# A change to a kernel

A Trainium2 kernel in raw Bass. Each change is traced through the code before it is run; then its result is given, and at the end why.

## The inputs

From the reference program:

~~~python
kernel_name = 'mk_conv_attn_hybrid_d4_conv_nchw512_r4_16571d'
~~~

The reference program's inputs, by name, type and shape:

~~~text
x: float32 [16, 128, 16, 16]
L0_conv_memory: float32 [256, 128]
L1_conv_w1: float32 [384, 128]
L1_conv_b1: float32 [384]
L1_conv_wa: float32 [128, 128]
L1_conv_ba: float32 [128]
L1_conv_wb: float32 [384, 128]
L1_conv_bb: float32 [384]
L1_conv_w2: float32 [128, 128]
L1_conv_b2: float32 [128]
L2_attn_wq: float32 [128, 128]
L2_attn_wk: float32 [128, 128]
L2_attn_wv: float32 [128, 128]
L2_attn_wo: float32 [128, 16]
L2_ffn_gate_w: float32 [16, 128]
L2_ffn_wg: float32 [16, 512, 128]
L2_ffn_wu: float32 [16, 512, 128]
L2_ffn_wd: float32 [16, 128, 512]
L2_ffn_swg: float32 [256, 128]
L2_ffn_swu: float32 [256, 128]
L2_ffn_swd: float32 [128, 256]
L3_attn_w_qkv: float32 [384, 128]
L3_attn_w_out: float32 [128, 128]
L3_ffn_W_router: float32 [128, 8]
L3_ffn_W1: float32 [8, 128, 512]
L3_ffn_b1: float32 [8, 512]
L3_ffn_W2: float32 [8, 512, 128]
L3_ffn_b2: float32 [8, 128]
~~~

## The kernel

This version passes the check below. Parts that the changes do not touch are left out, as marked.

~~~python
from contextlib import ExitStack
import concourse.bass as bass
from concourse import mybir
import numpy as np
F32 = mybir.dt.float32
BF16 = mybir.dt.bfloat16
I32 = mybir.dt.int32
U32 = mybir.dt.uint32
ALU = mybir.AluOpType
ACT = mybir.ActivationFunctionType
AX = mybir.AxisListType
P = 128
C = 128
B, HH, WW = 16, 16, 16
T = HH * WW
NT = B * T // P
MEM = 256
NH, HD = 8, 16
# ... lines 19 to 27 left out
    def sb(self, name, shape, dt=F32):
        return self.ctx.enter_context(self.nc.sbuf_tensor(name, shape, dt))
    def ps(self, name, shape, dt=F32):
        return self.ctx.enter_context(self.nc.psum_tensor(name, shape, dt))
    def sem(self, name):
        self.sems.append(self.nc.alloc_semaphore(name))
        return self.sems[-1]
# ... lines 35 to 63 left out
def prepare_and_first_norm(nc, top, x, memory, keep):
    with ExitStack() as ctx:
# ... lines 66 to 86 left out
        def _(pool):
# ... lines 88 to 91 left out
            pool.affine_select(out=keep.ident[:], in_=keep.ident[:], compare_op=ALU.not_equal, fill=1.0,
                               base=0, pattern=[[-1, P]], channel_multiplier=1).then_inc(const_ready, 1)
            v = keep.group4[:].rearrange("p (g k) -> p g k", k=4)
            pool.affine_select(out=v, in_=v, compare_op=ALU.is_ge, fill=0.0,
                               base=0, pattern=[[-4, 32], [0, 4]], channel_multiplier=1).then_inc(const_ready, 1)
            pool.wait_ge(const_ready, 5)
            pool.affine_select(out=v, in_=v, compare_op=ALU.is_ge, fill=0.0,
                               base=3, pattern=[[4, 32], [0, 4]], channel_multiplier=-1).then_inc(const_ready, 1)
# ... lines 100 to 105 left out
        def _(dve):
            dve.wait_ge(mem_in, 16)
            for m in range(2):
                dve.tensor_tensor_reduce(mem_sq[:, m, :], mem_rows[:, m, :], mem_rows[:, m, :], 1.0, 0.0,
                                         ALU.mult, ALU.add, mem_norm[:, m:m + 1]).then_inc(mem_len, 1)
# ... lines 111 to 113 left out
            dve.reciprocal(mem_norm[:, 2:4], mem_norm[:, 0:2]).then_inc(mem_len, 1)
            dve.wait_ge(mem_len, 5)
            for m in range(2):
                dve.tensor_scalar(mem_rows[:, m, :], mem_rows[:, m, :], mem_norm[:, 2 + m:3 + m], None,
                                  ALU.mult).then_inc(mem_step, 1)
# ... lines 119 to 137 left out
        self.both = s.sb(name + "_both", [P, 2, B])
# ... lines 139 to 148 left out
def norm_vector(dve, g, keep, eps=1e-5):
# ... lines 150 to 153 left out
    dve.tensor_tensor(g.sq[:], mean, mean, ALU.mult).then_inc(g.channel, 1)
# ... lines 155 to 160 left out
    dve.tensor_tensor(g.sq[:], g.group[:, 0, :], g.group[:, 0, :], ALU.mult).then_inc(g.step, 1)
    dve.wait_ge(g.step, 2)
    dve.scalar_tensor_tensor(g.gvar[:], g.group[:, 1, :], eps, g.sq[:], ALU.add, ALU.subtract).then_inc(g.step, 1)
    dve.wait_ge(g.rstd, 1)
    dve.reciprocal(keep.rstd[:], g.gstd[:]).then_inc(g.step, 1)
    dve.wait_ge(g.step, 4)
    dve.scalar_tensor_tensor(keep.shift[:], g.group[:, 0, :], -1.0, keep.rstd[:], ALU.mult, ALU.mult).then_inc(g.step, 1)
# ... lines 168 to 179 left out
def memory_lookup(nc, top, memory, xs_dram, keep):
    with ExitStack() as ctx:
# ... lines 182 to 201 left out
        peaked = s.sem("l0_peaked")
# ... lines 203 to 212 left out
        def _(act):
            def norm(b, u, early):
                if not early:
                    act.wait_ge(similar, b - 1)
                act.activation(xn[:, u].rearrange("p a b -> p (a b)"), keep.xc[:, b, :], ACT.Identity,
                               bias=keep.shift[:, bass.ds(b, 1)], scale=keep.rstd[:, bass.ds(b, 1)]).then_inc(normed, 1)
# ... lines 219 to 252 left out
        def _(pool):
# ... lines 254 to 263 left out
            pool.iota(keep.empty[:, :, C].bitcast(I32), pattern=[[P, SLOTS // P]], base=TOPK * B * T, channel_multiplier=1).then_inc(zeroed, 1)
# ... lines 265 to 270 left out
        def _(dve):
            def peak(b, u, early):
# ... lines 273 to 276 left out
                for h in range(2):
                    dve.max(best[:, u, h, :], ps_sim[u][:, h, :]).then_inc(peaked, 1)
            def index(b, u, early):
                dve.wait_ge(peaked, 2 * b + 2)
# ... lines 281 to 286 left out
            def threshold(b, u, early):
# ... lines 288 to 290 left out
                dve.tensor_scalar(least[:, u, :], length[:, u, :], 1e-12, 0.8, ALU.max, ALU.mult).then_inc(least_ready, 1)
            def decide(b, u, early):
                dve.wait_ge(peaked, 2 * b + 2)
# ... lines 294 to 297 left out
            def mask(b, u, early):
                dve.wait_ge(hit_ready, b + 1)
                for h in range(2):
# ... lines 301 to 303 left out
                    dve.tensor_scalar(rowm[:, u, h, :], row[:, u, h, :], hit[:, u, h:h + 1], None,
                                      ALU.mult).then_inc(masked, 1)
# ... lines 306 to 311 left out
            lagged(dve, B, 2, [(6, mask), (5, decide), (3, peak), (3, index), (4, threshold), (8, add), (9, count)])
# ... lines 313 to 323 left out
def gates(nc, top, w1_rows, w1_t, b1, wa_t, ba, wb_t, bb, w2_t, b2, keep):
    with ExitStack() as ctx:
# ... lines 326 to 340 left out
        peak = s.sb("peak", [P, B])
# ... lines 342 to 361 left out
        exped = s.sem("l1_exped")
# ... lines 363 to 383 left out
        def _(act):
            with act.Fori(0, B // 2) as b:
                act.activation(pad[:, b, 1:17, 1:17], keep.xc[:, b, :].rearrange("p (h w) -> p h w", w=WW),
                               ACT.Identity, bias=keep.shift2[:, bass.ds(b, 1)],
                               scale=keep.rstd2[:, bass.ds(b, 1)]).then_inc(padded, 1)
            act.wait_ge(hid_ps, 1)
            act.activation(hidden[:], ps_hid[:, 0:B], ACT.Gelu, bias=bas[:, 0:1]).then_inc(hid_sb, 1)
            act.wait_ge(soft, 6)
            act.activation(gate[:], hat[:], ACT.Exp).then_inc(exped, 1)
        @block.vector
        def _(dve):
            with dve.Fori(B // 2, B) as b:
                dve.tensor_scalar(pad[:, b, 1:17, 1:17], keep.xc[:, b, :].rearrange("p (h w) -> p h w", w=WW),
                                  keep.rstd2[:, bass.ds(b, 1)], keep.shift2[:, bass.ds(b, 1)], ALU.mult, ALU.add).then_inc(padded_dve, 1)
# ... lines 398 to 402 left out
            for n, src in enumerate((pad[:, :, 1, 1:17], pad[:, :, 16, 1:17], pad[:, :, 1:17, 1], pad[:, :, 1:17, 16])):
                dve.tensor_reduce(edge[:, n, :], src, AX.X, ALU.add).then_inc(summed, 1)
            dve.tensor_reduce(sums[:, STAY, :], inner, AX.XY, ALU.add).then_inc(summed, 1)
            dve.wait_ge(summed, 5)
            dve.tensor_tensor(diff[:, 0, :], edge[:, 0, :], edge[:, 1, :], ALU.subtract).then_inc(summed, 1)
            dve.tensor_tensor(diff[:, 1, :], edge[:, 2, :], edge[:, 3, :], ALU.subtract).then_inc(summed, 1)
            dve.wait_ge(summed, 7)
            for n, (d, op) in enumerate(((0, ALU.add), (0, ALU.subtract), (1, ALU.add), (1, ALU.subtract))):
                dve.tensor_tensor(sums[:, n, :], sums[:, STAY, :], diff[:, d, :], op).then_inc(summed, 1)
            dve.wait_ge(w_in, 16 * 8)
            dve.tensor_reduce(bsum[:, 0:1], b1s[:], AX.X, ALU.add).then_inc(pool_sb, 1)
            dve.wait_ge(pool_sb, 1)
            dve.tensor_scalar(bsum[:, 1:2], bsum[:, 0:1], float(T), None, ALU.mult).then_inc(pool_sb, 1)
# ... lines 416 to 422 left out
            dve.tensor_tensor(peak[:], hat[:, 0, :], hat[:, 1, :], ALU.max).then_inc(soft, 1)
            dve.wait_ge(soft, 4)
            dve.tensor_tensor(peak[:], peak[:], hat[:, 2, :], ALU.max).then_inc(soft, 1)
            dve.wait_ge(soft, 5)
            dve.tensor_tensor(hat[:], hat[:], peak[:, None, :].to_broadcast([P, 3, B]), ALU.subtract).then_inc(soft, 1)
            dve.wait_ge(exped, 1)
# ... lines 429 to 432 left out
            dve.reciprocal(peak[:], total[:]).then_inc(soft, 1)
            dve.wait_ge(soft, 9)
            dve.tensor_tensor(gate[:], gate[:], peak[:, None, :].to_broadcast([P, 3, B]), ALU.mult).then_inc(soft, 1)
# ... lines 436 to 441 left out
            dve.tensor_scalar(mixed[:], gate[:, 0, :], b1s[:, 0:1], None, ALU.mult).then_inc(soft, 1)
            for k in (1, 2):
                dve.wait_ge(soft, 15 + k)
                dve.scalar_tensor_tensor(mixed[:], gate[:, k, :], b1s[:, k:k + 1], mixed[:], ALU.mult, ALU.add).then_inc(soft, 1)
# ... lines 446 to 464 left out
def shifted_convolution(nc, top, xs_dram, keep):
    with ExitStack() as ctx:
        s = Space(nc, ctx, keep.spent)
        w2g = s.sb("w2g", [P, 2, 3, C])
        both = s.sb("both", [P, 2, 5, C])
# ... lines 470 to 487 left out
        def _(dve):
            def gate(b, u, early):
                if not early:
                    dve.wait_ge(joined, b - 1)
                for k in range(3):
                    dve.tensor_scalar(w2g[:, u, k, :], keep.w2t[:], keep.gate[:, k, bass.ds(b, 1)], None,
                                      ALU.mult).then_inc(gated, 1)
# ... lines 495 to 506 left out
        def _(act):
            def copy(b, u, early):
# ... lines 509 to 511 left out
                act.activation(both[:, u, 0:4, :], ps_both[u][:, 0, :].rearrange("p (a b) -> p a b", b=C), ACT.Copy).then_inc(copied, 1)
                act.activation(both[:, u, 4, :], ps_both[u][:, 1, 0:C], ACT.Copy).then_inc(copied, 1)
            def store(b, u, early):
                act.wait_ge(turned, b + 1)
                act.activation(keep.t[:, bass.ds(2 * b, 2), :], ps_t[u][:, 0:T].rearrange("p (a b) -> p a b", b=C),
                               ACT.Copy).then_inc(stored, 1)
# ... lines 518 to 544 left out
class TokenNorm:
# ... lines 546 to 562 left out
    def finish(self, dve):
        scale, shift = (v[:, self.first:self.end] for v in (self.keep.tscale, self.keep.tshift))
        dve.wait_ge(self.rooted, 1)
        dve.reciprocal(scale, scale).then_inc(self.inverted, 1)
        dve.wait_ge(self.inverted, 1)
        dve.scalar_tensor_tensor(shift, self.mv[:, :, 0], -1.0, scale, ALU.mult, ALU.mult).then_inc(self.ready, 1)
def soft_projections(nc, top, wqkv, wo, q_dram, keep):
    NG = 3 * NH
    with ExitStack() as ctx:
# ... lines 572 to 579 left out
        peak = s.sb("r_peak", [P, 2, NG])
# ... lines 581 to 597 left out
        peaked = s.sem("r_peaked")
        centred = s.sem("r_centred")
        exped = s.sem("r_exped")
# ... lines 601 to 618 left out
        def _(pool):
# ... lines 620 to 622 left out
            pool.tensor_copy(wod[:], wos[:, None, :].to_broadcast([P, NH, HD])).then_inc(spread, 1)
            pool.wait_ge(spread, 3)
            for n, (v, pat) in enumerate(((wod[:], [0, HD]), (keep.head8[:], None))):
                more = [pat] if pat else []
                pool.affine_select(out=v, in_=v, compare_op=ALU.is_ge, fill=0.0, base=0,
                                   pattern=[[-HD, NH]] + more, channel_multiplier=1).then_inc(spread, 1)
            pool.wait_ge(spread, 5)
            for n, (v, pat) in enumerate(((wod[:], [0, HD]), (keep.head8[:], None))):
                more = [pat] if pat else []
                pool.affine_select(out=v, in_=v, compare_op=ALU.is_ge, fill=0.0, base=HD - 1,
                                   pattern=[[HD, NH]] + more, channel_multiplier=-1).then_inc(spread, 1)
            def soften(j, u, early):
# ... lines 635 to 637 left out
                pool.tensor_tensor(soft[:, u], ex[:, u], inv[:, u, :, None].to_broadcast([P, NG, HD]), ALU.mult).then_inc(softened, 1)
            lagged(pool, NT, 2, [(6, soften)])
        @block.scalar
        def _(act):
            def norm(j, u, early):
                if not early:
                    act.wait_ge(turned, j - 1)
                act.activation(xn[:, u, :], keep.t[:, j, :], ACT.Identity, bias=keep.tshift[:, bass.ds(j, 1)],
                               scale=keep.tscale[:, bass.ds(j, 1)]).then_inc(normed, 1)
            def exp(j, u, early):
                act.wait_ge(centred, j + 1)
                if not early:
                    act.wait_ge(softened, j - 1)
                act.activation(ex[:, u], e[:, u], ACT.Exp, scale=10.0).then_inc(exped, 1)
            def unpack(j, u, early):
                act.wait_ge(soft_turned, j + 1)
                act.activation(q_t[:, bass.ds(j * P, P)], ps_t[u][:, 0:P], ACT.Copy).then_inc(unpacked, 1)
                act.activation(keep.k_t[:, bass.ds(j * P, P)], ps_t[u][:, P:2 * P], ACT.Copy).then_inc(unpacked, 1)
                if not early:
                    act.wait_ge(mixed, j - 1)
                act.activation(vt[:, u, :], ps_t[u][:, 2 * P:3 * P], ACT.Copy).then_inc(unpacked, 1)
# ... lines 659 to 662 left out
        def _(dve):
# ... lines 664 to 668 left out
            def find_peak(j, u, early):
                dve.wait_ge(projected, j + 1)
                if not early:
                    dve.wait_ge(centred, j - 1)
                dve.tensor_reduce(peak[:, u, :], ps_q[u][:, 0:3 * C].rearrange("p (g d) -> p g d", d=HD),
                                  AX.X, ALU.max).then_inc(peaked, 1)
            def centre(j, u, early):
                dve.wait_ge(peaked, j + 1)
                if not early:
                    dve.wait_ge(exped, j - 1)
                dve.tensor_tensor(e[:, u], ps_q[u][:, 0:3 * C].rearrange("p (g d) -> p g d", d=HD),
                                  peak[:, u, :, None].to_broadcast([P, NG, HD]), ALU.subtract).then_inc(centred, 1)
            def add_up(j, u, early):
                dve.wait_ge(exped, j + 1)
                if not early:
                    dve.wait_ge(inverted, j - 1)
                dve.tensor_reduce(total[:, u, :], ex[:, u], AX.X, ALU.add).then_inc(summed, 1)
            def invert(j, u, early):
# ... lines 687 to 689 left out
                dve.reciprocal(inv[:, u, :], total[:, u, :]).then_inc(inverted, 1)
# ... lines 691 to 696 left out
            lagged(dve, NT, 2, [(6, add_up), (4, find_peak), (6, invert), (4, centre), (10, v_out), (2, x_out)])
        @block.tensor
        def _(pe):
# ... lines 700 to 704 left out
            def project(j, u, early):
                pe.wait_ge(xt_ready, j + 1)
                if not early:
                    pe.wait_ge(centred, j - 1)
# ... lines 709 to 711 left out
                if not early:
                    pe.wait_ge(unpacked, 3 * (j - 1))
                for n in range(3):
                    last = pe.transpose(ps_t[u][:, n * P:(n + 1) * P], soft[:, u, n * NH:(n + 1) * NH, :], keep.ident[:])
                last.then_inc(soft_turned, 1)
            def mix(j, u, early):
                pe.wait_ge(unpacked, 3 * j + 3)
                if not early:
                    pe.wait_ge(v_ready, j - 1)
                pe.matmul(ps_v[u][:, 0:C], vt[:, u, :], wod[:], start=True, stop=True).then_inc(mixed, 1)
            pe.wait_ge(w_in, 32)
            pe.wait_ge(spread, 7)
            lagged(pe, NT, 2, [(9, mix), (7, turn_soft), (3, project), (1, turn)])
QUARTER = 64
GROUP = 4
# ... lines 727 to 749 stand in the diff
        ps_o = s.ps("a_ps_o", [P, 512])
        iota_ready = s.sem("a_iota_ready")
        q_loaded = [s.sem(f"a_q_loaded{i}") for i in range(4)]
        cleared = s.sem("a_cleared")
        qx_dve = s.sem("a_qx_dve")
        qx_pool = s.sem("a_qx_pool")
# ... lines 756 to 765 stand in the diff
        back_dve = s.sem("a_back_dve")
        summed = s.sem("a_summed")
        inverted = s.sem("a_inverted")
        scaled = s.sem("a_scaled")
        added = s.sem("a_added")
        counted = s.sem("a_counted")
        block = ctx.enter_context(nc.Block())
        place = [[0], [1], [2, 3], [0, 1]]
        chunks = [1, 1, 2, 2]
        units = [(None, 0, b, (0,)) for b in range(B)]
        for i in range(PER_Q):
            units += [(i, 1, b, (0,)) for b in range(B) if 14 * b // B == i]
            units += [(i, 2, b, (0, 1)) for b in range(B // 2) if 1 + 3 * b // 2 == i]
        for i in range(PER_Q):
            units += [(PER_Q + i, 2, b, (0, 1)) for b in range(B // 2, B) if 3 * (b - B // 2) // 2 == i]
            units += [(PER_Q + i, 3, b, (0,)) for b in range(B) if 3 + 11 * b // B == i]
        for i in range(PER_Q):
            units += [(2 * PER_Q + i, 3, b, (1,)) for b in range(B) if 3 + 11 * b // B == i]
# ... lines 784 to 787 left out
        def by_dve(n):
            return units[n][0] is None or units[n][0] < PER_Q
# ... lines 790 to 797 left out
        def items_before(q):
            return sum(units[n][0] is None or units[n][0] < PER_Q * q for n, _ in items)
        def score_buffer(no):
            return ps_score if no >= items_before(2) or no % 2 == 0 else ps_row[0][:, 1]
        def spread(eng, n, done):
            if n >= QX:
                eng.wait_ge(scored, item_no[n - QX, units[n - QX][3][-1]] + 1)
            eng.wait_ge(q_loaded[n % 4], 16 * (n // 4 + 1))
            eng.tensor_tensor(qx[:, n % QX], q_in[:, n % 4, :, None].to_broadcast([P, QUARTER, NH]),
                              keep.head8[:, None, :].to_broadcast([P, QUARTER, NH]), ALU.mult).then_inc(done, 1)
        back_no = {}
        for g in range(NGROUP):
            for k in range(chunks[g // PER_Q]):
                back_no[g, k] = len(back_no)
        def before(no):
            return (no + 1) // 2, no // 2
        def sums_at(g):
            q, i = divmod(g, PER_Q)
# ... lines 816 to 820 left out
        def _(pe):
            def score(n, k):
# ... lines 823 to 826 left out
                    pe.wait_ge(score_held, no)
                elif no >= 2:
                    pe.wait_ge(score_held, no - 1)
                pe.matmul(score_buffer(no)[:], keep.k_t[:, (2 * b + k) * P:(2 * b + k + 1) * P],
                          qx[:, n % QX], start=True, stop=True).then_inc(scored, 1)
            def turn_rows(g):
                q = g // PER_Q
                pe.wait_ge(score_held, items_before(q))
                if g >= 2:
                    pe.wait_ge(scanned, GROUP * (g - 1))
                for i in range(GROUP):
                    for k in range(chunks[q]):
                        at = (i * chunks[q] + k) * P
                        last = pe.transpose(ps_row[g % 2][:, at // 512, at % 512:at % 512 + P],
                                            held[place[q][k]][:, GROUP * g % QUARTER + i, :], keep.ident[:])
# ... lines 842 to 848 stand in the diff
                        a, d = before(no - 1)
                        if no % 2 == 0:
                            pe.wait_ge(back_act, a)
                        else:
                            pe.wait_ge(back_dve, d)
                    for i in range(GROUP):
                        last = pe.transpose(ps_back[no % 2][:, i * P:(i + 1) * P],
                                            z[:, g % ZR, i, k * P:(k + 1) * P], keep.ident[:])
                    last.then_inc(back_turned, 1)
            def weigh(q, m):
                n = PAIRS * q + m
                if m == 0:
                    a, d = before(back_no[PER_Q * q + PER_Q - 1, chunks[q] - 1] + 1)
                    pe.wait_ge(back_act, a)
                    pe.wait_ge(back_dve, d)
# ... lines 864 to 868 left out
                rows = slice(QUARTER * (q % 2), QUARTER * (q % 2) + QUARTER)
                for i in range(2):
                    b = 2 * m + i
                    for h in range(NH):
                        at = (NH * i + h) * (HD + 1)
                        for k in range(chunks[q]):
                            last = pe.matmul(ps_sum[rows, at:at + HD + 1], held[place[q][k]][:, :, NH * b + h],
                                             keep.vp[:, 2 * b + k, h, :], start=(k == 0), stop=(k == chunks[q] - 1))
# ... lines 877 to 880 left out
            for g in range(NGROUP):
                beside = [(n, k) for n in units_at(g) for k in units[n][3]]
                if g + 1 < NGROUP:
# ... lines 884 to 892 left out
            turn_back(NGROUP - 1)
            for q, m in last_sums:
                weigh(q, m)
        @block.scalar
        def _(act):
            def hold(n, k):
                _, q, b, _ = units[n]
                no = item_no[n, k]
                act.wait_ge(scored, no + 1)
                if q == 3:
                    act.wait_ge(summed, PAIRS * k + b // 2 + 1)
                act.activation(held[place[q][k]][:, :, NH * b:NH * b + NH],
                               score_buffer(no)[:].rearrange("p (t h) -> p t h", h=NH), ACT.Copy).then_inc(score_held, 1)
            def back(g):
                q = g // PER_Q
                for k in range(chunks[q]):
# ... lines 909 to 926 stand in the diff
                for n in units_at(g):
                    for k in units[n][3]:
                        hold(n, k)
                exp(g)
            back(NGROUP - 2)
            back(NGROUP - 1)
        @block.vector
        def _(dve):
            def scan(r):
                g, i = divmod(r, GROUP)
                nk = chunks[g // PER_Q]
                if i == 0:
                    dve.wait_ge(row_turned, g + 1)
                if r == 0:
# ... lines 941 to 971 stand in the diff
                sums = sum_buffer(q, m)[rows, 0:2 * NH * (HD + 1)].rearrange("p (i h d) -> p i h d", i=2, d=HD + 1)
                dve.wait_ge(summed, n + 1)
                dve.reciprocal(inv[rows, n % 2], sums[:, :, :, HD]).then_inc(inverted, 1)
                dve.wait_ge(inverted, n + 1)
                if n >= 2:
                    dve.wait_ge(added, n - 1)
                dve.tensor_tensor(o[rows, n % 2], sums[:, :, :, 0:HD],
                                  inv[rows, n % 2, :, :, None].to_broadcast([QUARTER, 2, NH, HD]), ALU.mult).then_inc(scaled, 1)
            def count(q, m):
                if q % 2 == 0:
                    return
                dve.wait_ge(added, PAIRS * q + m + 1)
# ... lines 984 to 989 stand in the diff
                spread(dve, n, qx_dve)
# ... lines 991 to 1001 stand in the diff
                if g >= 2:
                    back(g - 2)
                for q, m in (sums_at(g - 3) if g >= 3 else []):
                    count(q, m)
# ... lines 1006 to 1014 stand in the diff
                scale(q, m)
                if m:
                    count(q, m - 1)
            count(3, PAIRS - 1)
        @block.sync
        def _(sp):
            for n in range(U):
                _, q, b, _ = units[n]
                if n >= 4:
                    wait_spread(sp, n - 4)
                at = T * b + QUARTER * q
# ... lines 1026 to 1061 stand in the diff
                    pool.wait_ge(added, PAIRS * q + m + 1)
            for q, m in last_sums:
                add(q, m)
                pool.wait_ge(added, PAIRS * q + m + 1)
LOT = 4
HID = 512
KC = HID // P
XR = 8
class Moe:
    def __init__(self, s, name, experts, swiglu):
        self.name, self.n, self.swiglu = name, experts, swiglu
        self.tiles = (B * T * TOPK // P + experts) // 2 * 2
        self.up = [s.sb(f"{name}_up{i}", [P, experts, HID]) for i in range(2 if swiglu else 1)]
        self.down = s.sb(f"{name}_down", [P, experts, KC, C])
        if not swiglu:
# ... lines 1077 to 1080 left out
        self.of_tile = s.sb(f"{name}_of_tile", [P, self.tiles], I32)
        self.up_in = [s.sem(f"{name}_up_in{i}") for i in range(2)]
        self.down_in = s.sem(f"{name}_down_in")
def load_experts(sp, m, up, down, b1=None, b2=None):
# ... lines 1085 to 1090 left out
    if b1 is not None:
        sp.dma_start(m.b1[:], b1).then_inc(m.down_in, 16)
        sp.dma_start(m.b2[:], b2[None, :, :].to_broadcast([P, m.n, C])).then_inc(m.down_in, 16)
def route(nc, top, m, router, loads, xn, keep):
    E, N = m.n, NT * m.n
    name = m.name
    with ExitStack() as ctx:
        s = Space(nc, ctx, keep.spent)
        def sb(what, shape, dt=F32):
            return s.sb(f"{name}_{what}", shape, dt)
        def sem(what):
            return s.sem(f"{name}_{what}")
# ... lines 1103 to 1107 left out
        both = sb("both", [P, NT, E])
# ... lines 1109 to 1111 left out
        at = sb("at", [P, NT])
# ... lines 1113 to 1115 left out
        order_i = sb("order_i", [P, E], I32)
        order = sb("order", [P, E])
        number_i = sb("number_i", [P, m.tiles], I32)
        number = sb("number", [P, m.tiles])
        before = sb("before", [P, P])
        count = sb("count", [P, E])
        whole_i = sb("whole_i", [P, E], I32)
# ... lines 1123 to 1134 left out
        step, exped, ranked = sem("step"), sem("exped"), sem("ranked")
# ... lines 1136 to 1141 left out
        def _(pool):
            for k in range(TOPK):
                pool.iota(xn[k][:, :, C].bitcast(I32), pattern=[[P, NT]], base=k * B * T, channel_multiplier=1).then_inc(numbered, 1)
            pool.memset(before[:], 1.0).then_inc(const, 1)
            pool.iota(order_i[:], pattern=[[1, E]], base=-64, channel_multiplier=0).then_inc(const, 1)
            pool.iota(number_i[:], pattern=[[1, m.tiles]], base=0, channel_multiplier=0).then_inc(const, 1)
            pool.wait_ge(const, 3)
            pool.affine_select(out=before[:], in_=before[:], compare_op=ALU.is_gt, fill=0.0, base=0,
                               pattern=[[1, P]], channel_multiplier=-1).then_inc(const, 1)
# ... lines 1151 to 1157 left out
        def _(act):
            def norm(j, u, early):
                act.activation(xn[0][:, j, 0:C], keep.t[:, j, :], ACT.Identity, bias=keep.tshift[:, bass.ds(j, 1)],
                               scale=keep.tscale[:, bass.ds(j, 1)]).then_inc(normed, 1)
# ... lines 1162 to 1165 left out
            act.activation(lg[:], lg[:], ACT.Exp).then_inc(exped, 1)
# ... lines 1167 to 1193 left out
        def _(dve):
# ... lines 1195 to 1208 left out
            done = [0]
            def then(ins):
                ins.then_inc(step, 1)
                done[0] += 1
                dve.wait_ge(step, done[0])
            def over(v):
                return v[:, :, None].to_broadcast([P, NT, E])
            orders = order[:, None, :].to_broadcast([P, NT, E])
            then(dve.tensor_reduce(at[:], lg[:], AX.X, ALU.max))
            then(dve.tensor_tensor(lg[:], lg[:], over(at), ALU.subtract))
            dve.wait_ge(exped, 1)
            then(dve.tensor_reduce(at[:], lg[:], AX.X, ALU.add))
            then(dve.reciprocal(inv[:], at[:]))
            then(dve.tensor_tensor(lg[:], lg[:], over(inv), ALU.mult))
            for k in range(TOPK):
                then(dve.tensor_reduce(m.weight[:, k, :], lg[:], AX.X, ALU.max))
                then(dve.tensor_tensor(tmp[:], lg[:], over(m.weight[:, k, :]), ALU.is_equal))
                then(dve.tensor_tensor(low[:], tmp[:], orders, ALU.mult))
                then(dve.tensor_reduce(idx[:], low[:], AX.X, ALU.min))
                then(dve.tensor_tensor(pick[k][:], orders, over(idx), ALU.is_equal))
                if k == 0:
                    then(dve.scalar_tensor_tensor(lg[:], pick[0][:], -4.0, lg[:], ALU.mult, ALU.add))
            dve.tensor_tensor(both[:], pick[0][:], pick[1][:], ALU.add).then_inc(ranked, 1)
            if not m.swiglu:
                then(dve.tensor_tensor(at[:], m.weight[:, 0, :], m.weight[:, 1, :], ALU.add))
                then(dve.reciprocal(inv[:], at[:]))
                then(dve.tensor_tensor(m.weight[:], m.weight[:], inv[:, None, :].to_broadcast([P, TOPK, NT]), ALU.mult))
# ... lines 1236 to 1253 left out
            then(dve.tensor_tensor(first[:], ends[:], whole[:], ALU.subtract))
            then(dve.tensor_tensor(own[:], src[:], own[:], ALU.subtract))
            then(dve.scalar_tensor_tensor(own[:], first[:, :, None].to_broadcast([P, E, NT]), float(P), own[:], ALU.mult, ALU.add))
            then(dve.tensor_tensor(both[:], ps_in[:, 0:N].rearrange("p (j e) -> p j e", e=E),
                                   own[:].rearrange("p e j -> p j e"), ALU.add))
            for k in range(TOPK):
                then(dve.tensor_tensor(tmp[:], both[:], pick[k][:], ALU.mult))
                then(dve.tensor_reduce(slot_f[:, :, k], tmp[:], AX.X, ALU.add))
            then(dve.tensor_copy(m.slot[:], slot_f[:]))
            then(dve.tensor_tensor(passed[:], number[:, :, None].to_broadcast([P, m.tiles, E]),
                                   ends[:, None, :].to_broadcast([P, m.tiles, E]), ALU.is_ge))
            then(dve.tensor_reduce(of_f[:], passed[:], AX.X, ALU.add))
            then(dve.tensor_scalar(of_f[:], of_f[:], float(E - 1), None, ALU.min))
            then(dve.tensor_copy(m.of_tile[:], of_f[:]))
def dispatch(nc, top, m, xs_dram, xn, shared, keep):
    with ExitStack() as ctx:
# ... lines 1270 to 1306 left out
        def _(act):
            def stage(j, u, early):
                if not early:
                    act.wait_ge(turned, j - 1)
                act.activation(xs[:, u, :], xn[0][:, j, 0:C], ACT.Copy).then_inc(staged, 1)
# ... lines 1312 to 1316 left out
            def h_out(j, u, early):
# ... lines 1318 to 1320 left out
                act.activation(ht[:, u], ps_h[u][:, 0:H].rearrange("p (a b) -> p a b", b=P), ACT.Copy).then_inc(ht_ready, 1)
            lagged(act, NT, 2, [(0, stage), (4, silu), (6, h_out)])
        @block.vector
        def _(dve):
# ... lines 1325 to 1329 left out
            def multiply(j, u, early):
# ... lines 1331 to 1333 left out
                dve.tensor_tensor(hid[:, u, :], act_g[:, u, :], ps_u[u][:, H:2 * H], ALU.mult).then_inc(multiplied, 1)
# ... lines 1335 to 1368 left out
def experts(nc, top, m, xs_dram, ys_dram, keep):
    name, M = m.name, m.tiles
    with ExitStack() as ctx:
# ... lines 1372 to 1408 left out
        def _(pool):
# ... lines 1410 to 1414 left out
            def place(j, u, early):
# ... lines 1416 to 1422 left out
            else:
                weights_in(pool)
                lagged(pool, M, XR, [(0, place), (6, store)])
# ... lines 1426 to 1455 left out
        def _(act):
            def place(j, u, early):
# ... lines 1458 to 1460 left out
                act.activation(w_up[0][:, u % 2, :], m.up[0][:, e, :], ACT.Copy).then_inc(placed[0], 1)
                if again(j, 4):
                    act.wait_ge(downed, j - 3)
                act.activation(w_down[:, u % 4], m.down[:, e], ACT.Copy).then_inc(down_placed, 1)
# ... lines 1465 to 1470 left out
            lagged(act, M, XR, ([(3, silu)] if m.swiglu else []) + [(1, place)])
        @block.vector
        def _(dve):
# ... lines 1474 to 1478 left out
            def place(j, u, early):
# ... lines 1480 to 1483 left out
            def hidden(j, u, early):
# ... lines 1485 to 1489 left out
                if m.swiglu:
                    dve.tensor_tensor(ht[:, u % 2].rearrange("p a b -> p (a b)"), act_g[:, u % 2, :], ps_up[1][u % 2][:],
                                      ALU.mult).then_inc(ht_ready, 1)
# ... lines 1493 to 1506 left out
            lagged(dve, M, XR, [(5, y_out), (1, x_out)] + ([(1, place)] if m.swiglu else []) + [(3, hidden)])
def fetch(sp, ys_dram, y, n, done):
    rows = ys_dram[0:TOPK * B * T, :].rearrange("(k n i p) c -> n k p i c", k=TOPK, i=LOT, p=P)
    for k in range(TOPK):
        sp.dma_start(y[:, :, k, :], rows[n, k]).then_inc(done[k], 16)
def combine(nc, top, m, ys_dram, keep, tiles=NT, out=None):
    name = m.name
    with ExitStack() as ctx:
# ... lines 1515 to 1541 left out
        def _(dve):
            for n in range(tiles // LOT):
                for k in range(TOPK):
                    dve.wait_ge(fetched[n % 4][k], 16 * (n // 4 + 1))
                    for i in range(LOT):
# ... lines 1547 to 1549 left out
                        dve.scalar_tensor_tensor(keep.t[:, j, :], y[:, n % 4, i, k, :], m.weight[:, k, j:j + 1],
                                                 keep.t[:, j, :], ALU.mult, ALU.add).then_inc(added, 1)
# ... lines 1552 to 1568 left out
        def _(act):
            def copy(b, u, early):
# ... lines 1571 to 1573 left out
                act.activation(image[:, u, :], ps_t[u][:, 0:T], ACT.Copy).then_inc(copied, 1)
            in_turn(act, B, 4, copy)
UN = 6
def timetable(eng, parts):
# ... lines 1578 to 1580 left out
    def step(base, u, static):
        for lag, each, body in parts:
            ahead, i = divmod(u - lag, UN)
# ... lines 1584 to 1588 left out
            else:
                body(base + ahead, i, ahead % 2, False)
# ... lines 1591 to 1599 left out
def causal_attention(nc, top, wqk, wv, wout, m, ys_dram, keep):
    with ExitStack() as ctx:
# ... lines 1602 to 1613 left out
        peak = s.sb("c_peak", [P, 2, 4])
# ... lines 1615 to 1617 left out
        on = s.sb("c_on", [P, 2, 2 * NH, HD])
# ... lines 1619 to 1625 left out
        (w_in, const, normed, turned, xt_ready, qk_done, v_done, qk_out, v_out, kx_ready, scored, peaked, centred,
         exped, e_turned, back_act, back_dve, weighed, inverted, o_ready, o_turned, ot_ready, y_done, added) = (
            s.sem("c_" + x) for x in ("w_in", "const", "normed", "turned", "xt_ready", "qk_done", "v_done", "qk_out",
                                      "v_out", "kx_ready", "scored", "peaked", "centred", "exped", "e_turned",
                                      "back_act", "back_dve", "weighed", "inverted", "o_ready", "o_turned",
# ... lines 1631 to 1652 left out
        def _(pool):
# ... lines 1654 to 1657 left out
            pool.affine_select(out=mask[:, 0, :].rearrange("p (a b) -> p a b", b=P), in_=mask[:, 0, :].rearrange("p (a b) -> p a b", b=P),
                               compare_op=ALU.is_ge, fill=-1e30, base=0, pattern=[[0, 4], [-1, P]],
                               channel_multiplier=1).then_inc(const, 1)
            pool.affine_select(out=mask[:, 1, :].rearrange("p (a b) -> p a b", b=T), in_=mask[:, 1, :].rearrange("p (a b) -> p a b", b=T),
                               compare_op=ALU.is_ge, fill=-1e30, base=P, pattern=[[0, 2], [-1, T]],
                               channel_multiplier=1).then_inc(const, 1)
            def spread(b, i, u, early):
# ... lines 1665 to 1667 left out
                pool.tensor_tensor(kx[:, u], k_[:, u, None, :].to_broadcast([P, NH, T]),
                                   keep.head8[:, :, None].to_broadcast([P, NH, T]), ALU.mult).then_inc(kx_ready, 1)
            timetable(pool, [(4, False, spread)])
        @block.scalar
        def _(act):
            def norm(b, i, u, early):
# ... lines 1674 to 1677 left out
                for h in range(2):
                    j = 2 * b + h
                    act.activation(xn[:, u, h, :], keep.t[:, j, :], ACT.Identity, bias=keep.tshift[:, bass.ds(j, 1)],
                                   scale=keep.tscale[:, bass.ds(j, 1)]).then_inc(normed, 1)
            def qk(b, i, u, early):
# ... lines 1683 to 1686 left out
                act.activation(q[:, u, :], ps_qk[:, 0:T], ACT.Copy).then_inc(qk_out, 1)
                act.activation(k_[:, u, :], ps_qk[:, T:2 * T], ACT.Copy).then_inc(qk_out, 1)
            def exp(b, i, u, early):
                act.wait_ge(centred, UN * b + i + 1)
                act.activation(e[:, i % 3, :], e[:, i % 3, :], ACT.Exp, scale=float(HD) ** -0.5).then_inc(exped, 1)
            def back(b, i, u, early):
                if i % 2 == 0:
# ... lines 1694 to 1698 left out
                    act.activation(pt[:, 0, :], ps_t[0][:], ACT.Copy).then_inc(back_act, 1)
            def ot_out(b, i, u, early):
# ... lines 1701 to 1703 left out
                act.activation(ot[:, u].rearrange("p a b -> p (a b)"), ps_x[:, 0:T], ACT.Copy).then_inc(ot_ready, 1)
# ... lines 1705 to 1711 left out
        def _(dve):
# ... lines 1713 to 1723 left out
            def centre(b, i, u, early):
                _, _, heads, keys = unit(i)
                n = UN * b + i
                sc = ps_s[i % 2][:].rearrange("p (h s) -> p h s", s=keys)
                dve.wait_ge(scored, n + 1)
                dve.tensor_reduce(peak[:, i % 2, 0:heads], sc, AX.X, ALU.max).then_inc(peaked, 1)
                dve.wait_ge(peaked, n + 1)
                if not early or UN * b + i >= 3:
                    dve.wait_ge(e_turned, n - 2)
                dve.tensor_tensor(e[:, i % 3, :].rearrange("p (h s) -> p h s", s=keys), sc,
                                  peak[:, i % 2, 0:heads, None].to_broadcast([P, heads, keys]), ALU.subtract).then_inc(centred, 1)
            def back(b, i, u, early):
                if i % 2 == 1:
# ... lines 1737 to 1739 left out
                    dve.tensor_copy(pt[:, 1, :], ps_t[1][:]).then_inc(back_dve, 1)
            def o_norm(b, i, u, early):
                sums = ps_o[:, 0:2 * NH * (HD + 1)].rearrange("p (g d) -> p g d", d=HD + 1)
                dve.wait_ge(weighed, UN * b + UN)
                dve.reciprocal(inv[:, u, :], sums[:, :, HD]).then_inc(inverted, 1)
# ... lines 1745 to 1747 left out
                dve.tensor_tensor(on[:, u], sums[:, :, 0:HD], inv[:, u, :, None].to_broadcast([P, 2 * NH, HD]), ALU.mult).then_inc(o_ready, 1)
# ... lines 1749 to 1755 left out
            def take_late(b, i, u, early):
                n = UN * b + i if isinstance(b, int) else LATE
                if n < LATE:
                    j = EARLY + n
                    for k in range(TOPK):
# ... lines 1761 to 1763 left out
                        dve.scalar_tensor_tensor(keep.t[:, j, :], rows[:, n // LOT % 2, n % LOT, k, :], m.weight[:, k, j:j + 1],
                                                 keep.t[:, j, :], ALU.mult, ALU.add).then_inc(taken, 1)
# ... lines 1766 to 1776 left out
            timetable(dve, [(2, True, take_late), (3, True, norm_late), (17, False, o_norm), (2, False, x_out), (5, False, v), (7, True, centre), (10, True, back),
                            (19, False, add)])
        @block.tensor
        def _(pe):
# ... lines 1781 to 1803 left out
            def score(b, i, u, early):
# ... lines 1805 to 1808 left out
                if not early or UN * b + i >= 2:
                    pe.wait_ge(centred, n - 1)
# ... lines 1811 to 1813 left out
            def turn_e(b, i, u, early):
                pe.wait_ge(exped, UN * b + i + 1)
                if not early or UN * b + i >= 2:
                    pe.wait_ge(back_act if i % 2 == 0 else back_dve, 3 * b + i // 2)
# ... lines 1818 to 1820 left out
            def weigh(b, i, u, early):
                tile, h0, heads, keys = unit(i)
                pe.wait_ge(back_act if i % 2 == 0 else back_dve, 3 * b + i // 2 + 1)
                if i == 0 and (not isinstance(b, int) or b):
                    pe.wait_ge(o_ready, b)
                chunks = keys // P
                for n in range(heads):
                    h = h0 + n
                    at = (tile * NH + h) * (HD + 1)
# ... lines 1830 to 1950 left out
~~~

## The check

Each version is built for the chip and then run in the instruction-level simulator with its race detector on. The run must end, and the outputs must be finite and agree with the reference within bounds. A version can fail by a data race, a semaphore race, a deadlock, NaN or inf, wrong values, a read of memory that it has not written, or a refusal by the build. The simulator fills memory that was never written with NaN and refuses most reads of bytes that still belong to an earlier tile.

## Change 1, to the kernel above

~~~diff
--- before.py
+++ after.py
@@ -727,23 +727,28 @@
 NGROUP = T // GROUP
 PER_Q = QUARTER // GROUP
 ZR = 3
-QX = 3
+QX = 2
 PAIRS = B // 2
+YR = 2
+FAR = -30000.0
 def rosa_attention(nc, top, q_dram, keep):
     with ExitStack() as ctx:
         s = Space(nc, ctx, keep.spent)
         held = [s.sb(f"a_held{i}", [P, QUARTER, BH]) for i in range(4)]
         qx = s.sb("a_qx", [P, QX, QUARTER, NH])
         q_in = s.sb("a_q_in", [P, 4, QUARTER])
-        iota = s.sb("a_iota", [P, T])
-        prior = s.sb("a_prior", [P, 4, T])
-        y = s.sb("a_y", [P, 2, T + 1])
+        y = s.sb("a_y", [P, YR * GROUP, T + 1])
+        factor = s.sb("a_factor", [P, T + P])
         z = s.sb("a_z", [P, ZR, GROUP, T])
         peak = s.sb("a_peak", [P, 2, GROUP])
-        bias = s.sb("a_bias", [P, 2, GROUP])
+        place_of = s.sb("a_place_of", [P, 2])
         inv = s.sb("a_inv", [P, 2, 2, NH])
         o = s.sb("a_o", [P, 2, 2, NH, HD])
         iota_i = held[3][:, 0:2, :].rearrange("p a b -> p (a b)").bitcast(I32)
+        column_i = held[3][:, 2, 0:2].bitcast(I32)
+        steps = held[3][:, 4:6, :].rearrange("p a b -> p (a b)")
+        inverse = held[3][:, 8:10, :].rearrange("p a b -> p (a b)")
+        share = held[3][:, 6:8, :].rearrange("p a b -> p (a b)")
         ps_row = [s.ps(f"a_ps_row{i}", [P, 2, 512]) for i in range(2)]
         ps_back = [s.ps(f"a_ps_back{i}", [P, 512]) for i in range(2)]
         ps_score = s.ps("a_ps_score", [P, 512])
@@ -756,10 +761,12 @@
         scored = s.sem("a_scored")
         score_held = s.sem("a_score_held")
         row_turned = s.sem("a_row_turned")
-        prior_ready = s.sem("a_prior_ready")
+        share_ready = s.sem("a_share_ready")
+        share_made = s.sem("a_share_made")
+        factor_ready = s.sem("a_factor_ready")
         scanned = s.sem("a_scanned")
         peaked = s.sem("a_peaked")
-        bias_ready = s.sem("a_bias_ready")
+        centred = s.sem("a_centred")
         exped = s.sem("a_exped")
         back_turned = s.sem("a_back_turned")
         back_act = s.sem("a_back_act")
@@ -842,7 +849,7 @@
                 last.then_inc(row_turned, 1)
             def turn_back(g):
                 q = g // PER_Q
-                pe.wait_ge(exped, GROUP * (g + 1))
+                pe.wait_ge(exped, g + 1)
                 for k in range(chunks[q]):
                     no = back_no[g, k]
                     if no >= 2:
@@ -909,18 +916,20 @@
                     no = back_no[g, k]
                     if no % 2 == 0:
                         act.wait_ge(back_turned, no + 1)
-                        r = GROUP * g % QUARTER
-                        act.activation(held[place[q][k]][:, r:r + GROUP, :].rearrange("p a b -> p (a b)"),
-                                       ps_back[0][:], ACT.Copy).then_inc(back_act, 1)
+                        for i in range(GROUP):
+                            r = GROUP * g + i
+                            done = act.activation(held[place[q][k]][:, r % QUARTER, :], ps_back[0][:, i * P:(i + 1) * P],
+                                                  ACT.Copy, scale=factor[:, P * k + r:P * k + r + 1])
+                        done.then_inc(back_act, 1)
             def exp(g):
-                act.wait_ge(bias_ready, g + 1)
-                for i in range(GROUP):
-                    n = GROUP * g + i + 1
-                    act.activation(z[:, g % ZR, i, 0:n], z[:, g % ZR, i, 0:n], ACT.Exp, bias=bias[:, g % 2, i:i + 1],
-                                   scale=10.0).then_inc(exped, 1)
+                act.wait_ge(centred, g + 1)
+                wide = GROUP * (g + 1)
+                act.activation(z[:, g % ZR, :, 0:wide], z[:, g % ZR, :, 0:wide], ACT.Exp, scale=10.0).then_inc(exped, 1)
+            for k in range(2):
+                act.wait_ge(share_ready, k + 1)
+                act.activation(factor[:, T * k:T + P * k], share[:, P:] if k else steps, ACT.Exp, scale=10.0).then_inc(factor_ready, 1)
             for n in range(B):
                 hold(n, 0)
-            act.wait_ge(cleared, 3)
             for g in range(NGROUP):
                 if g >= 2:
                     back(g - 2)
@@ -941,31 +950,28 @@
                     dve.wait_ge(cleared, 3)
                 else:
                     dve.wait_ge(scanned, r)
-                if r >= 2:
-                    dve.wait_ge(peaked, r - 1)
+                if i == 0 and g >= YR:
+                    dve.wait_ge(centred, g - YR + 1)
                 at = i * nk * P
-                dve.scalar_tensor_tensor(y[:, r % 2, 1:r + 2], y[:, (r + 1) % 2, 0:r + 1], 1.0,
+                dve.scalar_tensor_tensor(y[:, r % (YR * GROUP), 1:r + 2], y[:, (r - 1) % (YR * GROUP), 0:r + 1], 1.0,
                                          ps_row[g % 2][:, at // 512, at % 512:at % 512 + r + 1],
                                          ALU.add, ALU.mult).then_inc(scanned, 1)
-            def add_prior(r):
-                g, i = divmod(r, GROUP)
-                if i == 0 and g >= ZR:
-                    dve.wait_ge(back_turned, back_no[g - ZR, chunks[(g - ZR) // PER_Q] - 1] + 1)
-                if i == 0 and g >= 2:
-                    dve.wait_ge(exped, GROUP * (g - 1))
-                dve.wait_ge(prior_ready, r + 1)
-                dve.wait_ge(scanned, r + 1)
-                dve.tensor_tensor_reduce(z[:, g % ZR, i, 0:r + 1], y[:, r % 2, 1:r + 2], prior[:, r % 4, 0:r + 1],
-                                         1.0, -3.0e38, ALU.add, ALU.max, peak[:, g % 2, i:i + 1]).then_inc(peaked, 1)
+            def top(g):
+                at = g % YR * GROUP
+                dve.wait_ge(scanned, GROUP * (g + 1))
+                dve.tensor_reduce(peak[:, g % 2, :], y[:, at:at + GROUP, 1:GROUP * (g + 1) + 1],
+                                  AX.X, ALU.max).then_inc(peaked, 1)
             def back(g):
                 q = g // PER_Q
                 for k in range(chunks[q]):
                     no = back_no[g, k]
                     if no % 2 == 1:
                         dve.wait_ge(back_turned, no + 1)
-                        r = GROUP * g % QUARTER
-                        dve.tensor_copy(held[place[q][k]][:, r:r + GROUP, :].rearrange("p a b -> p (a b)"),
-                                        ps_back[1][:]).then_inc(back_dve, 1)
+                        r = GROUP * g
+                        dve.wait_ge(factor_ready, 2)
+                        dve.tensor_tensor(held[place[q][k]][:, r % QUARTER:r % QUARTER + GROUP, :],
+                                          ps_back[1][:].rearrange("p (a b) -> p a b", b=P),
+                                          factor[:, P * k + r:P * k + r + GROUP, None].to_broadcast([P, GROUP, P]), ALU.mult).then_inc(back_dve, 1)
             def scale(q, m):
                 n = PAIRS * q + m
                 rows = slice(QUARTER * (q % 2), QUARTER * (q % 2) + QUARTER)
@@ -984,6 +990,14 @@
                 for b in (2 * m, 2 * m + 1):
                     j = 2 * b + q // 2
                     dve.bn_stats(keep.tbn[:, j, :], keep.t[:, j, :]).then_inc(counted, 1)
+            dve.wait_ge(iota_ready, 2)
+            dve.tensor_copy(share, iota_i).then_inc(share_made, 1)
+            dve.tensor_copy(place_of[:], column_i).then_inc(share_made, 1)
+            dve.wait_ge(share_made, 2)
+            dve.reciprocal(inverse, share).then_inc(share_made, 1)
+            dve.wait_ge(share_made, 3)
+            for k in range(2):
+                dve.tensor_scalar(share if k else steps, inverse, place_of[:, k:k + 1], 1.0, ALU.mult, ALU.min).then_inc(share_ready, 1)
             for n in range(B):
                 spread(dve, n, qx_dve)
             for n in units_at(0):
@@ -991,11 +1005,8 @@
             for g in range(NGROUP):
                 for i in range(GROUP):
                     scan(GROUP * g + i)
-                    if g or i:
-                        add_prior(GROUP * g + i - 1)
                     if i == 0 and g:
-                        dve.wait_ge(peaked, GROUP * g)
-                        dve.tensor_scalar(bias[:, (g - 1) % 2, :], peak[:, (g - 1) % 2, :], -10.0, None, ALU.mult).then_inc(bias_ready, 1)
+                        top(g - 1)
                     if i == 2:
                         for q, m in (sums_at(g - 1) if g else []):
                             scale(q, m)
@@ -1006,9 +1017,7 @@
                 for n in units_at(g + 1):
                     if by_dve(n):
                         spread(dve, n, qx_dve)
-            add_prior(T - 1)
-            dve.wait_ge(peaked, T)
-            dve.tensor_scalar(bias[:, (NGROUP - 1) % 2, :], peak[:, (NGROUP - 1) % 2, :], -10.0, None, ALU.mult).then_inc(bias_ready, 1)
+            top(NGROUP - 1)
             back(NGROUP - 2)
             back(NGROUP - 1)
             for q, m in last_sums:
@@ -1026,36 +1035,36 @@
                 sp.dma_start(q_in[:, n % 4, :], q_dram[:, at:at + QUARTER]).then_inc(q_loaded[n % 4], 16)
         @block.gpsimd
         def _(pool):
-            def position(r):
-                if r >= 4:
-                    pool.wait_ge(peaked, r - 3)
-                pool.tensor_scalar(prior[:, r % 4, 0:r + 1], iota[:, 0:r + 1], 1.0 / (r + 1), None, ALU.mult).then_inc(prior_ready, 1)
+            def centre(g):
+                wide = GROUP * (g + 1)
+                at = g % YR * GROUP
+                pool.wait_ge(peaked, g + 1)
+                if g >= ZR:
+                    pool.wait_ge(back_turned, back_no[g - ZR, chunks[(g - ZR) // PER_Q] - 1] + 1)
+                pool.tensor_tensor(z[:, g % ZR, :, 0:wide], y[:, at:at + GROUP, 1:wide + 1],
+                                   peak[:, g % 2, :, None].to_broadcast([P, GROUP, wide]), ALU.subtract).then_inc(centred, 1)
             def add(q, m):
                 n = PAIRS * q + m
                 rows = slice(QUARTER * (q % 2), QUARTER * (q % 2) + QUARTER)
-                pool.wait_ge(prior_ready, priors)
+                pool.wait_ge(centred, centres)
                 pool.wait_ge(qx_pool, expanded)
                 pool.wait_ge(scaled, n + 1)
                 j = 4 * m + q // 2
                 at = keep.t[rows, j:j + 3:2, :].rearrange("p i (h d) -> p i h d", d=HD)
                 pool.tensor_tensor(at, at, o[rows, n % 2], ALU.add).then_inc(added, 1)
+            pool.iota(iota_i, pattern=[[1, T]], base=1, channel_multiplier=0).then_inc(iota_ready, 1)
+            pool.iota(column_i, pattern=[[P, 2]], base=0, channel_multiplier=1).then_inc(iota_ready, 1)
+            pool.memset(y[:].rearrange("p a b -> p (a b)"), FAR).then_inc(cleared, 1)
+            pool.wait_ge(cleared, 1)
+            pool.memset(y[:, :, 0], 0.0).then_inc(cleared, 1)
             pool.memset(z[:].rearrange("p a b c -> p (a b c)"), 0.0).then_inc(cleared, 1)
-            pool.memset(y[:].rearrange("p a b -> p (a b)"), 0.0).then_inc(cleared, 1)
-            pool.iota(iota_i, pattern=[[1, T]], base=0, channel_multiplier=0).then_inc(iota_ready, 1)
-            pool.wait_ge(iota_ready, 1)
-            pool.tensor_copy(iota[:], iota_i).then_inc(iota_ready, 1)
-            pool.wait_ge(iota_ready, 2)
-            pool.memset(bias[:].rearrange("p a b -> p (a b)"), 0.0).then_inc(cleared, 1)
-            for r in range(GROUP):
-                position(r)
+            pool.wait_ge(cleared, 3)
             for g in range(NGROUP):
-                if g + 1 < NGROUP:
-                    for i in range(GROUP):
-                        position(GROUP * (g + 1) + i)
                 for n in units_at(g + 1):
                     if not by_dve(n):
                         spread(pool, n, qx_pool)
-                priors = min(GROUP * (g + 2), T)
+                centre(g)
+                centres = g + 1
                 expanded = sum(not by_dve(n) and units[n][0] <= g + 1 for n in range(U))
                 for q, m in (sums_at(g - 1) if g else []):
                     add(q, m)
~~~

### Trace

1. The hunks in order.
- Constants and buffers: `QX` 3→2; `YR = 2`, `FAR = -30000.0`. `iota`, `prior` and `bias` go. `y` becomes [P, 8, 257]; `factor` [P, 384] and `place_of` [P, 2] arrive. `column_i`, `steps`, `inverse`, `share` are views of `held[3]`.
- Semaphores: `share_ready`, `share_made`, `factor_ready`, `centred` replace `prior_ready`, `bias_ready`.
- PE: `turn_back` waits `exped` at g+1.
- ACT: `back` becomes four scaled copies out of `ps_back[0]`; `exp` is one instruction per group; a prologue fills `factor`.
- DVE: `scan` uses 8 rows of `y`; `add_prior` becomes `top`; `back` becomes a multiply; a prologue makes the shares.
- Pool: `position` becomes `centre`; the memsets and iotas change.

2. Algebra. The old value was exp(10(y + s/(r+1)) - 10·peak). The new one is exp(10(y - max y)) times `factor` = exp(10·min(s/(r+1), 1)). The two differ by a constant per row r, and `scale` divides by the summed ones column, so the result is the same. `factor` is at most e^10, about 22026, so nothing overflows.

3. Indices of `factor`. For k=0 the columns are 0..255, at r. For k=1 the group is at least 32, so r runs 128..255 and `P*k + r` runs 256..383. The prologue writes `factor[:, T*k:T + P*k]`: 0:256 from `steps`, then 256:384 from `share[:, P:]`, whose first column is r=128. `column_i` has pattern [[128, 2]] with multiplier 1, so it holds p and p+128, the position on that partition after the transpose. `iota_i` has base 1, hence r+1. All agree.

4. Prologue order. DVE waits `iota_ready` 2 and copies `share` and `place_of`. `share_made` 2 precedes the reciprocal, and `share_made` 3 precedes the writes of `steps` and `share`. ACT waits `share_ready` k+1 before each Exp. Rows 0:2, 2, 4:6, 6:8 and 8:10 of `held[3]` are disjoint. The next writer of `held[3]` is ACT's `hold` for quarter 2. It waits `scored`, which PE posts after waiting `score_held` from ACT instructions later than ACT's own reads, and it comes after `share_ready` 2, so the DVE accesses have ended. Closed.

5. Is any byte of `y` unwritten or wrong? Pool fills it with FAR, waits `cleared` 1, then zeroes column 0. r=0 reads row 7, column 0, which is 0. r=1 reads row 0, columns 0:2. r=8 rewrites row 0, columns 1:10, where columns 1:2 were used before. r=255 writes row 7, columns 1:257, inside 257. Columns past r+1 stay FAR, so after `centre` and Exp they give exp(-300000 or so) = 0. Columns of z past `wide` stay 0 from the memset, and an earlier use of the slot was narrower. DVE waits `cleared` 3 at r=0. Closed.

6. Reuse of `y` and `peak`. Group g's first scan waits `centred` at g-1, so groups 0..g-2 are centred. Group 2 overwrites rows 0..3 after `centred` 1, which is the read of group 0. `top(g)` writes `peak[:, g % 2]` after those scans, hence after `centre(g-2)`. `top` waits `scanned` 4(g+1), and Pool waits `peaked` g+1. Closed by `dve.wait_ge(centred, g - YR + 1)`.

7. Reuse of z. `centre(3)` waits `back_turned` for group 0's last chunk, so PE has read slot 0. ACT waits `centred` g+1, and PE waits `exped` g+1 with one increment per group. The final value is 64 on both. The removed `act.wait_ge(cleared, 3)` is covered: Pool waits `cleared` 3 before the first `centre`.

8. `back`. DVE reads `ps_back[1]` as its one PSUM input and `factor` from SBUF, after `factor_ready` 2; shapes are [P, 4, 128] throughout. On ACT, `scale=factor[:, ...]` is a [P, 1] operand, which ScalarE takes; the Trainium skill states scale may be a per-partition pointer. Only the fourth copy increments `back_act`. Are the first three covered? The skill calls ScalarE's queue strict FIFO, and the increment is on the last instruction of that stream, so the earlier ones finish ahead of it on an in-order pipe.

9. ACT reads `factor`, which it wrote, with no wait on `factor_ready`. The skill warns that same-engine read-after-write needs a semaphore. Here `back(0)` waits `back_turned` 1, which follows `exped` 1, posted by a later ACT instruction than both `factor` writes, through PE. On an in-order pipe the writes are complete by then. That closes it, with the same reliance as step 8.

10. `QX = 2`. `spread(n)` waits for the last score of unit n-2. Units per group: at i=7 quarter 1 gives b=8 and b=9 and quarter 2 gives b=4, so three. In groups 16..31, i=3 has quarter 2 b=10 and quarter 3 b=0, 1, three again. With three slots the third spread needed a score of an earlier group; now it needs the first unit of its own group.

11. Does that close a cycle? At the end of g=6 DVE spreads group 7's third unit, needing b=8 scored, which PE does in trip 7. `top(6)` stands in DVE's trip 7, so `turn_back(6)` cannot pass until DVE moves on. On Pool, the third spread of group 19 precedes `centre(18)`, and needs both chunks of b=10 scored, likewise before `turn_back(18)`. The score buffers alternate there (`no` below `items_before(2)`), so the two scores need only items that ACT held ahead of `exp(18)`. `turn_rows(8)` needs `scanned` 28, already met, and `turn_rows(20)` needs 76, which is group 18 scanned and free of `centre(18)`. So it runs if PE issues those first scores before `turn_back(g-1)`; a cycle forms if not. PE's order inside the trip (884 to 892) is left out. No printed line closes the cycle.

12. Start-up with two slots: DVE's first 16 spreads need `scored`, PE needs `score_held`, and ACT reaches `hold` after `share_ready` 2, which DVE posts before any spread. No cycle.

13. Space. Removed: `iota` 1024, `prior` 4096, old `y` 2056, `bias` 32, one `qx` slot 2048, in all 9256. Added: `y` 8224, `factor` 1536, `place_of` 8, in all 9768. Growth is 512 bytes a partition. The kept buffers are not all printed, so no total can be formed.

14. Pool's `tensor_tensor` has only SBUF operands, and its two `y` memsets are ordered by the wait. `add` waits `centred` at `centres`, Pool's own last count, already posted or pending ahead of it. No fault.

15. Weighing. Data flow, values, slot reuse and counts close. The riskiest access is the overwrite of `y` by the next-but-one group, closed by `dve.wait_ge(centred, g - YR + 1)`. The remaining risk is a hang through `QX = 2` with three units in a group, which rests on unprinted PE order; a smaller one is the 512 bytes. The forecast is a pass, with a deadlock as the main alternative.

Verdict before the run: it passes the check (chance of passing: 62 in 100).

### Result

The version passed the check. It also gave the right result on a Trainium2 chip.

## Why change 1 passed

A near version failed with a data race:

~~~text
RaceCondition: Serialization hazard (Pool instruction with Q7 core 4 reading SBUF partitions 64-79 then Pool instruction with Q7 core 0 reading SBUF partitions 64-79): the earlier instruction is Pool instruction #162 and engine Pool is only synchronized with Pool instructions through #161 when the current instruction issues; two Q7 cores both reading, or both writing, the same 16 SBUF partitions at the same time can corrupt data and hang the Pool engine (seen on trn2 hardware). Make the Pool engine wait for the earlier instruction's completion before it issues the current one.
Earlier instruction:
[cut]
~~~

From that version to this one:

~~~diff
--- before.py
+++ after.py
@@ -1047,4 +1047,5 @@
                 n = PAIRS * q + m
                 rows = slice(QUARTER * (q % 2), QUARTER * (q % 2) + QUARTER)
+                pool.wait_ge(centred, centres)
                 pool.wait_ge(qx_pool, expanded)
                 pool.wait_ge(scaled, n + 1)
@@ -1064,4 +1065,5 @@
                         spread(pool, n, qx_pool)
                 centre(g)
+                centres = g + 1
                 expanded = sum(not by_dve(n) and units[n][0] <= g + 1 for n in range(U))
                 for q, m in (sums_at(g - 1) if g else []):
~~~

The easiest place to break was Pool's `add`. `centre` works on all 128 partitions from 0, so its core 4 reads 64-79. For odd q, `add` uses `rows = slice(QUARTER * (q % 2), ...)`, starting at partition 64, so its core 0 reads the same 64-79. The operands need not share any bytes; the same 16 partitions suffice.

The deciding rule comes from the message: two Q7 cores both reading, or both writing, one such block can corrupt data and hang Pool, so Pool must wait for the earlier instruction. The Trainium skill's GPSIMD page says consecutive Pool instructions are not a barrier between cores, and warns of stale reads.

`centres = g + 1` and `pool.wait_ge(centred, centres)` in `add` supply that wait. The near version lacked exactly these two lines. Its message shows Pool synchronised only through #161, with no wait for #162; the pair is likely `centre`, then `add` with odd q, since the message does not name the statements.

`qx_pool` is last raised by a `spread` that stands ahead of `centre(g)`, so waiting on it does not cover that `centre`. The kernel before the change had `pool.wait_ge(prior_ready, priors)` in the same place. Removing `position` removed that wait's subject, and `centred` replaces it. In the printed tail, `pool.wait_ge(added, PAIRS * q + m + 1)` after each `add` orders the other direction.

The trace in hindsight. The forecast rested on steps 5 to 9 closing data flow and reuse, but the real hazard was not examined. Step 14 quotes the deciding wait, "`add` waits `centred` at `centres`", and checks only that it cannot block, not that cores 4 and 0 would meet on partitions 64-79.

Step 11 rested on the left-out PE order and left a cycle through `QX = 2` open; the passing run settles that this version does not hang. Step 13 could form no total; the build settles that the net 512 bytes (9768 added, 9256 removed) fit. Steps 8 and 9 leaned on in-order ACT completion; the simulator raised nothing, and the right result was also seen on a chip, which does not prove that ordering rule.

To carry over. When a Pool instruction starting at partition 0 replaces another ahead of one starting at partition 64, check that Pool waits for the new instruction's completion before the shifted one, even if they share no bytes.
